# Start-up order of the fused attention and FFN kernel: zero fill of part of the key stack and a constants wait ahead of two SBUF-to-SBUF DMA transposes on the sync queue

A Trainium2 kernel in raw Bass, reviewed for correctness before it was run.

## The reference

~~~python
import numpy as np
import jax
import jax.numpy as jnp
def _softmax(x, axis=-1):
    return jax.nn.softmax(x, axis=axis)
def _gelu(x):
    return jax.nn.gelu(x, approximate=True)
def _silu(x):
    return jax.nn.silu(x)
def _sigmoid(x):
    return jax.nn.sigmoid(x)
def _layernorm(x, axis=-1, eps=1e-05):
    m = jnp.mean(x, axis=axis, keepdims=True)
    v = jnp.var(x, axis=axis, keepdims=True)
    return (x - m) / jnp.sqrt(v + eps)
def _scatter_add(tgt, idx, src, axis=0):
    return tgt.at[idx].add(src)
def _segment_sum(src, seg, n):
    return jax.ops.segment_sum(src, seg, n)
kernel_name = 'mk_seq_postln_d1_jaxref_r4_934021'
def setup_inputs(seed: int=0):
    np.random.seed(seed)
    _w = jnp.asarray
    def _L0_attn_setup():
        import jax, jax.numpy as jnp
        import numpy as np
        B, T, D_MODEL = (2, 256, 256)
        H, DEPTH = (8, 5)
        DH = D_MODEL // H
        key = jax.random.key(seed)
        k_x, k_wp, k_bp, k_wv, k_wo = jax.random.split(key, 5)
        x = jax.random.normal(k_x, (B, T, D_MODEL), dtype=jnp.float32)
        Wp = jax.random.normal(k_wp, (D_MODEL, H * DEPTH), dtype=jnp.float32) * 0.02
        bp = jnp.zeros((H * DEPTH,), dtype=jnp.float32)
        Wv = jax.random.normal(k_wv, (D_MODEL, D_MODEL), dtype=jnp.float32) * 0.02
        Wo = jax.random.normal(k_wo, (D_MODEL, D_MODEL), dtype=jnp.float32) * 0.02
        return {'x': x, 'Wp': Wp, 'bp': bp, 'Wv': Wv, 'Wo': Wo}
    _L0_attn_in = _L0_attn_setup()
    def _L0_ffn_setup():
        import jax, jax.numpy as jnp
        import numpy as np
        DIM = 256
        HIDDEN = 768
        SCALE = 1.0 / 127.0
        def _dequant(w_int, dtype):
            return w_int.astype(dtype) * jnp.asarray(SCALE, dtype)
        key = jax.random.key(seed)
        k_x, k_g, k_u, k_d = jax.random.split(key, 4)
        x = jax.random.normal(k_x, (4, 512, DIM), dtype=jnp.float32)
        w_gate = jax.random.randint(k_g, (HIDDEN, DIM), -127, 128, dtype=jnp.int32)
        w_up = jax.random.randint(k_u, (HIDDEN, DIM), -127, 128, dtype=jnp.int32)
        w_down = jax.random.randint(k_d, (DIM, HIDDEN), -127, 128, dtype=jnp.int32)
        return {'x': x, 'w_gate': w_gate, 'w_up': w_up, 'w_down': w_down}
    _L0_ffn_in = _L0_ffn_setup()
    _d = {'L0_attn_x': _L0_attn_in['x'], 'L0_attn_Wp': _L0_attn_in['Wp'], 'L0_attn_bp': _L0_attn_in['bp'], 'L0_attn_Wv': _L0_attn_in['Wv'], 'L0_attn_Wo': _L0_attn_in['Wo'], 'L0_ffn_w_gate': _L0_ffn_in['w_gate'], 'L0_ffn_w_up': _L0_ffn_in['w_up'], 'L0_ffn_w_down': _L0_ffn_in['w_down']}
    _x0 = _d['L0_attn_x']
    _d['L0_attn_x'] = jax.random.normal(jax.random.fold_in(jax.random.key(seed), 1), (8, 1024, 256), dtype=_x0.dtype)
    del _x0
    return _d
def reference(L0_attn_x, L0_attn_Wp, L0_attn_bp, L0_attn_Wv, L0_attn_Wo, L0_ffn_w_gate, L0_ffn_w_up, L0_ffn_w_down):
    def _L0_attn_ref(x, Wp, bp, Wv, Wo):
        import jax, jax.numpy as jnp
        import numpy as np
        B, T, D_MODEL = (2, 256, 256)
        H, DEPTH = (8, 5)
        DH = D_MODEL // H
        Bx, Tx, d = x.shape
        paths = jax.nn.sigmoid(x @ Wp + bp)
        paths = paths.reshape(Bx, Tx, H, DEPTH).transpose(0, 2, 1, 3)
        pq = paths[:, :, :, None, :]
        pk = paths[:, :, None, :, :]
        agree = pq * pk + (1.0 - pq) * (1.0 - pk)
        sim = jnp.cumprod(agree, axis=-1).sum(axis=-1) / DEPTH
        mask = jnp.triu(jnp.ones((Tx, Tx), dtype=bool), k=1)
        sim = jnp.where(mask[None, None], -jnp.inf, sim)
        attn = jax.nn.softmax(sim, axis=-1)
        V = (x @ Wv).reshape(Bx, Tx, H, DH).transpose(0, 2, 1, 3)
        ctx = jnp.einsum('bhqk,bhkd->bhqd', attn, V)
        ctx = ctx.transpose(0, 2, 1, 3).reshape(Bx, Tx, d)
        return ctx @ Wo
    def _L0_ffn_ref(x, w_gate, w_up, w_down):
        import jax, jax.numpy as jnp
        import numpy as np
        DIM = 256
        HIDDEN = 768
        SCALE = 1.0 / 127.0
        def _dequant(w_int, dtype):
            return w_int.astype(dtype) * jnp.asarray(SCALE, dtype)
        wg = _dequant(w_gate, x.dtype)
        wu = _dequant(w_up, x.dtype)
        wd = _dequant(w_down, x.dtype)
        gate = jnp.einsum('bsd,hd->bsh', x, wg)
        up = jnp.einsum('bsd,hd->bsh', x, wu)
        h = jax.nn.silu(gate) * up
        return jnp.einsum('bsh,dh->bsd', h, wd)
    x = L0_attn_x
    x = _layernorm(x + _L0_attn_ref(x, L0_attn_Wp, L0_attn_bp, L0_attn_Wv, L0_attn_Wo), axis=-1)
    x = _layernorm(x + _L0_ffn_ref(x, L0_ffn_w_gate, L0_ffn_w_up, L0_ffn_w_down), axis=-1)
    return x
_drawn_inputs = setup_inputs
def setup_inputs(seed=0):
    import zlib
    import numpy as np
    out = dict(_drawn_inputs(seed))
    spreads = {'L0_attn_bp': (0.0, 0.8)}
    factors = {'L0_attn_Wp': 8.0, 'L0_attn_Wv': 4.439, 'L0_attn_Wo': 4.431}
    for name, (base, spread) in spreads.items():
        noise = np.random.default_rng([zlib.crc32(name.encode()), seed]).standard_normal(out[name].shape)
        drawn = base * np.exp(spread * noise) if base else spread * noise
        out[name] = jnp.asarray(drawn.astype(out[name].dtype))
    for name, factor in factors.items():
        out[name] = (out[name] * factor).astype(out[name].dtype)
    return out
~~~

## The kernel before

This version read memory that it had not written, or went out of bounds:

~~~text
RuntimeError: Attempt to read data for sbuf tensor key_stack (id: 14) accessed memory that's uninitialized
~~~

Parts that the change does not touch are left out, as marked.

~~~python
from contextlib import ExitStack
import concourse.bass as bass
from concourse import mybir
P = 128
ALU = mybir.AluOpType
ACT = mybir.ActivationFunctionType
AX = mybir.AxisListType
F32 = mybir.dt.float32
F16 = mybir.dt.float16
BF16 = mybir.dt.bfloat16
I32 = mybir.dt.int32
RMAX = bass.bass_isa.ReduceOp.max
DEPTH = 5
NF = 2 ** DEPTH
QUANT = 1.0 / 127.0
EPS = 1e-5
CH = 512
P_SLOTS = 3
HSLOTS = 3
LAG = 2
def seq_postln_kernel(nc, x, xT, Wp, bp, Wv, Wo, wgT, wuT, wdT, out):
    B, T, D = x.shape
    H = Wp.shape[1] // DEPTH
    DH = D // H
    F = wgT.shape[1]
    NT = T // P
    KD = D // P
    NG = H // 4
    NC = T // CH
    TC = CH // P
    M1 = F // P
    HD = H * DEPTH
    HT = NT // 2
    VZ = D + HD
    assert DH == 32 and NF == 32 and KD == 2 and NG == 2 and NC == 2 and M1 == 6 and NT == 8
    CHUNKS = [(c, g) for c in range(NC) for g in range(NG)]
    STEPS = [(q, c, g, j) for q, (c, g) in enumerate(CHUNKS) for j in range(TC * (c + 1))]
    NS = len(STEPS)
    NQ = len(CHUNKS)
    DIAG = [i for i, (q, c, g, j) in enumerate(STEPS) if j >= TC * c]
    ADD_FROM = {2: 3, 3: 1}
    ADDED = [i for i, (q, c, g, j) in enumerate(STEPS) if q in ADD_FROM and j >= ADD_FROM[q]]
    ADDS = [i for i in ADDED if STEPS[i][3] > ADD_FROM[STEPS[i][0]]]
    NA = len(ADD_FROM)
    LAST = {q: max(i for i, s in enumerate(STEPS) if s[0] == q) for q in range(NQ)}
    GROUP_END = {g: max(i for i, s in enumerate(STEPS) if s[2] == g) + 1 for g in range(NG)}
    GATES = NC * M1
    STACK_DMAS = 4 * 2
# ... lines 49 to 64 left out
    BETWEEN = {
# ... lines 66 to 90 left out
    BATCH_AT = {"stats": 2, "rsqrt": 2, "apply": 2}
    LAST_BETWEEN = {
# ... lines 93 to 104 left out
                + gate_pair(b, 6) + gate_pair(b, 7) + halves(b, 6) + gate_pair(b, 8) + halves(b, 7)
                + gate_pair(b, 9) + halves(b, 8) + gate_pair(b, 10) + halves(b, 9) + gate_pair(b, 11) + halves(b, 10)
                + halves(b, 11) + norm(1, b, 0) + [("apply", 1, b, 0), ("store", b, 0)]
                + [step for s in range(2) for step in down(b, 1, s)
                   + [("stats_half", b, 1, s), ("apply_half", b, 1, s), ("store_half", b, 1, s)]])
    def between(b, i):
        found = []
        for what, *n in (LAST_BETWEEN if b == B - 1 and i in LAST_BETWEEN else BETWEEN)[i]:
            at = BATCH_AT.get(what, 1) - 1
            n[at] += b
            if 0 <= n[at] < B and (what not in ("load_x", "load_xT") or n[at] > 0):
                found += [(what, *n)]
        return found
    def first_projections():
        plan = [("scale",)]
        for h in range(2):
            plan += vz(0, *range(HT * h, HT * (h + 1))) + [("bias", 0, h), ("squash", 0, h), ("features", 0, h)]
        for c in range(NC):
            for g in range(NG):
                plan += turn_f(0, g, c)
        plan += [("phi_store", 0, 0), ("stack", 0, 0), ("phi_store", 0, 1), ("load_xT", 1)]
        return plan
    def attention(s):
        b, i = divmod(s, NS)
        plan = []
        if b < B:
            plan += [("scores", b, i), ("exps", b, i)]
            if i in DIAG:
                plan += [("mask", b, i)]
            if s == 0:
                plan += [("weights",)]
        if s >= 1 and (s - 1) % NS in ADDS and s <= B * NS:
            plan += [("sum", *divmod(s - 1, NS))]
        plan += between(b, i)
        if LAG <= s < B * NS - 1:
            b, i = divmod(s - LAG, NS)
            plan += [("weigh", b, i)] + [("normalise", b, q) for q in range(NQ) if LAST[q] == i]
        return plan
    PLAN = first_projections()
    for s in range(B * NS):
        PLAN += attention(s)
    ENDING = len(PLAN)
    PLAN += ending()
    FIRST_GATE = min(n for n, e in enumerate(PLAN) if e[0] == "gate")
    MISC, misc_uses, turn = {}, [0] * 6, 0
    for at, (what, *n) in enumerate(PLAN):
        if what in ("scale", "vz", "turn_f", "project", "turn_x1", "gate", "up", "down"):
            k = turn % (2 if at < ENDING else 6)
            MISC[(what, *n)] = (k, misc_uses[k])
            misc_uses[k] += 1
            turn += 1
    TURNS = {tuple(n): at for at, n in enumerate([n for what, *n in PLAN if what == "turn_f"])}
    NORM = {tuple(n): at for at, n in enumerate([n for what, *n in PLAN if what == "stats"])}
    with ExitStack() as ctx:
        def sb(name, shape, dt):
            return ctx.enter_context(nc.sbuf_tensor(name, shape, dt))
        def sem(name):
            return ctx.enter_context(nc.semaphore(name))
        xT_sb = sb("xT_sb", [P, KD, T], F32)
        x_sb = sb("x_sb", [P, NT, D], F32)
        vz_sb = sb("vz_sb", [P, 2, NT, VZ], F32)
        z_sb = sb("z_sb", [P, NT, HD], F32)
        u_sb = sb("u_sb", [P, NT * H, DEPTH], F32)
        feat = sb("feat", [P, NT * H, NF], F32)
        phi_hi = sb("phi_hi", [P, NG, T], F16)
        phi_lo = sb("phi_lo", [P, NG, T], F16)
        key_stack = sb("key_stack", [P, H, T], F16)
        query_stack = sb("query_stack", [P, H, T], F16)
        probs = sb("probs", [P, P_SLOTS, 4, CH], F32)
        ctxT = sb("ctxT", [P, NG, CH], F32)
        ctx_raw = sb("ctx_raw", [P, CH], F32)
        den_turned = sb("den_turned", [P, CH // 32, 32], F32)
        den_recip = sb("den_recip", [P, CH // 32, 1], F32)
        den_inv = sb("den_inv", [P, CH], F32)
        acc = sb("acc", [P, 4, CH], F32)
        x1 = sb("x1", [P, NT, D], F32)
        x1T_hi = sb("x1T_hi", [P, KD, T], F16)
        x1T_lo = sb("x1T_lo", [P, KD, T], F16)
        WN = KD * F
        HB = M1 * CH // 2
        work = sb("work", [P, 2 * HB + (2 + 2 + HSLOTS) * CH], F32)
        hid_hi = work[:, 0:HB].bitcast(F16).rearrange("p (m n) -> p m n", m=M1)
        hid_lo = work[:, HB:2 * HB].bitcast(F16).rearrange("p (m n) -> p m n", m=M1)
        tanh_g = work[:, 2 * HB:2 * HB + 2 * CH].rearrange("p (s n) -> p s n", s=2)
        gated = work[:, 2 * HB + 2 * CH:2 * HB + 4 * CH].rearrange("p (s n) -> p s n", s=2)
        hid = work[:, 2 * HB + 4 * CH:2 * HB + (4 + HSLOTS) * CH].rearrange("p (s n) -> p s n", s=HSLOTS)
        w_int = [work[:, n * WN:(n + 1) * WN].bitcast(I32) for n in range(3)]
        w_rest = work[:, 3 * WN:4 * WN]
        wvp_sb = sb("wvp_sb", [P, KD, VZ], F32)
        bp_sb = sb("bp_sb", [P, HD], F32)
        wo_sb = sb("wo_sb", [P, KD, D], F32)
        w_parts = sb("w_parts", [P, 3, 3, WN], BF16)
        ident = sb("ident", [P, P], F32)
        ones = sb("ones", [P, 32], F32)
        scale_row = sb("scale_row", [1, P], F32)
        feat_scale = sb("feat_scale", [P, 1], F32)
        neg_half = sb("neg_half", [P, TC], F32)
        bn = sb("bn", [P, TC, 6], F32)
        mv = sb("mv", [P, TC, 2], F32)
        var_eps = sb("var_eps", [P, TC], F32)
        rstd = sb("rstd", [P, TC], F32)
        w_max = sb("w_max", [P, 4], F32)
        w_gmax = sb("w_gmax", [P, 4], F32)
        rest_max = sb("rest_max", [P, 3], F32)
        w_one = sb("w_one", [P, 2], F32)
        w_prod = sb("w_prod", [P, 1], F32)
        w_inv = sb("w_inv", [P, 1], F32)
        hid_scale = sb("hid_scale", [P, 1], F32)
        out_scale = sb("out_scale", [P, 1], F32)
        wide = sb("wide", [1, 1], I32)
        slot = [ctx.enter_context(nc.psum_tensor(f"slot{n}", [P, 2, CH], F32)) for n in range(2)]
        ctx_ps = ctx.enter_context(nc.psum_tensor("ctx_ps", [P, CH], F32))
        den_ps = ctx.enter_context(nc.psum_tensor("den_ps", [P, CH], F32))
        misc = [ctx.enter_context(nc.psum_tensor(f"misc{n}", [P, CH], F32)) for n in range(2)]
        misc += [slot[n][:, k, :] for n in range(2) for k in range(2)]
        xT_in = sem("xT_in")
        x_in = sem("x_in")
        weights_in = sem("weights_in")
        ints_in = sem("ints_in")
        wo_in = sem("wo_in")
        phi_stored = [sem(f"phi{g}_stored") for g in range(NG)]
        stacks_in = [sem(f"stacks{g}_in") for g in range(NG)]
        out_stored = [sem(f"out{c}_stored") for c in range(NC)]
        ident_ready = sem("ident_ready")
        consts_ready = sem("consts_ready")
        scale_ready = sem("scale_ready")
        misc_filled = [sem(f"misc{n}_filled") for n in range(6)]
        misc_drained = [sem(f"misc{n}_drained") for n in range(6)]
        slot_filled = [sem(f"slot{n}_filled") for n in range(2)]
        slot_drained = [sem(f"slot{n}_drained") for n in range(2)]
        z_ready = sem("z_ready")
        u_ready = sem("u_ready")
        feat_ready = sem("feat_ready")
        phi_hi_ready = sem("phi_hi_ready")
        masked = sem("masked")
        pv_done = sem("pv_done")
        ctx_out = sem("ctx_out")
        den_out = sem("den_out")
        summed = sem("summed")
        acc_used = sem("acc_used")
        den_recip_ready = sem("den_recip_ready")
        den_inv_ready = sem("den_inv_ready")
        ctxT_ready = sem("ctxT_ready")
        bn_ready = sem("bn_ready")
        mv_ready = sem("mv_ready")
        var_ready = sem("var_ready")
        rstd_ready = sem("rstd_ready")
        ln_done = sem("ln_done")
        x1T_hi_ready = sem("x1T_hi_ready")
        tanh_ready = sem("tanh_ready")
        gated_ready = sem("gated_ready")
        hid_hi_ready = sem("hid_hi_ready")
        hid_lo_ready = sem("hid_lo_ready")
        split_step = sem("split_step")
        w_max_ready = sem("w_max_ready")
        w_gmax_ready = sem("w_gmax_ready")
        ffn_scale_step = sem("ffn_scale_step")
        weights_split = sem("weights_split")
        phi_dram = nc.dram_tensor("phi_dram", (2, H * NF, T), F16, kind="Internal").ap()
        x_v = x.rearrange("b (t p) d -> b p t d", p=P)
        xT_v = xT.rearrange("b (k p) t -> b p k t", p=P)
        out_v = out.rearrange("b (t p) d -> b p t d", p=P)
        block = ctx.enter_context(nc.Block())
        @block.sync
        def _(sp):
            def load_xT(b):
                k, n = MISC["vz", b - 1, NT - 1]
                sp.wait_ge(misc_filled[k], n + 1)
                sp.dma_start(xT_sb[:, :, :], xT_v[b, :, :, :]).then_inc(xT_in, 16)
            def load_x(b):
                k, n = MISC["project", b - 1, 1, 1]
                sp.wait_ge(misc_drained[k], n + 1)
                sp.dma_start(x_sb[:, :, :], x_v[b, :, :, :]).then_inc(x_in, 16)
            def phi_store(b, g):
                for c in range(NC):
                    k, n = MISC["turn_f", b, g, c]
                    sp.wait_ge(misc_drained[k], n + 1)
                if b >= 1:
                    sp.wait_ge(stacks_in[g], 16 * STACK_DMAS * b)
                for r, part in enumerate((phi_hi, phi_lo)):
                    sp.dma_start(phi_dram[r, g * P:(g + 1) * P, :], part[:, g, :]).then_inc(phi_stored[g], 16)
            def stack(b, g):
                if b >= 1:
                    sp.wait_ge(slot_filled[1], NS * (b - 1) + GROUP_END[g])
                sp.wait_ge(phi_stored[g], 16 * 2 * (b + 1))
                for q in range(4):
                    for dest, r in ((key_stack, q // 2), (query_stack, q % 2)):
                        sp.dma_start(dest[32 * q:32 * q + 32, 4 * g:4 * g + 4, :],
                                     phi_dram[r, g * P:(g + 1) * P, :].rearrange("(h p) n -> p h n", p=NF))\
                            .then_inc(stacks_in[g], 16)
            def store_half(b, c, s):
                sp.wait_ge(ln_done, TC * len(NORM) + 2 * (s + 1))
                tiles = slice(TC * c + 2 * s, TC * c + 2 * s + 2)
                sp.dma_start(out_v[b, :, tiles, :], x1[:, tiles, :]).then_inc(out_stored[c], 16)
            def store(b, c):
                sp.wait_ge(ln_done, TC * (NORM[1, b, c] + 1))
                sp.dma_start(out_v[b, :, TC * c:TC * (c + 1), :],
                             x1[:, TC * c:TC * (c + 1), :]).then_inc(out_stored[c], 16)
            sp.dma_start(xT_sb[:, :, :], xT_v[0, :, :, :]).then_inc(xT_in, 16)
            tr = sem("tr")
            for k in range(2):
                sp.dma_start(x1T_hi[:, k, 0:128], key_stack[:, 0, k*128:(k+1)*128], transpose=True).then_inc(tr, 16)
            sp.wait_ge(tr, 32)
            sp.dma_start(wvp_sb[:, :, 0:D], Wv.rearrange("(k p) n -> p k n", p=P)).then_inc(weights_in, 16)
            sp.dma_start(wvp_sb[:, :, D:VZ], Wp.rearrange("(k p) n -> p k n", p=P)).then_inc(weights_in, 16)
            sp.dma_start(bp_sb[:, :], bp.rearrange("(a n) -> a n", a=1).partition_broadcast(P)).then_inc(weights_in, 16)
            for n, w in enumerate((wgT, wuT)):
                sp.dma_start(w_int[n].rearrange("p (k n) -> p k n", k=KD),
                             w.rearrange("(k p) n -> p k n", p=P)).then_inc(ints_in, 16)
            sp.dma_start(w_int[2].rearrange("p (m n) -> p m n", m=M1),
                         wdT.rearrange("(m p) n -> p m n", p=P)).then_inc(ints_in, 16)
            sp.dma_start(wo_sb[:, :, :], Wo.rearrange("(k p) n -> p k n", p=P)).then_inc(wo_in, 16)
            sp.dma_start(x_sb[:, :, :], x_v[0, :, :, :]).then_inc(x_in, 16)
            for what, *n in PLAN:
                if what == "load_xT":
                    load_xT(*n)
                elif what == "load_x":
                    load_x(*n)
                elif what == "phi_store":
                    phi_store(*n)
                elif what == "stack":
                    stack(*n)
                elif what == "store":
                    store(*n)
                elif what == "store_half":
                    store_half(*n)
            for c in range(NC):
                sp.wait_ge(out_stored[c], 16 * (B + (c == NC - 1)))
        @block.gpsimd
        def _(pool):
            pool.memset(ident[:, :], 0.0).then_inc(ident_ready, 1)
            pool.memset(neg_half[:, :], -0.5).then_inc(consts_ready, 1)
            pool.memset(ones[:, :], 1.0).then_inc(consts_ready, 1)
            pool.wait_ge(ident_ready, 1)
            pool.affine_select(out=ident[:, :], in_=ident[:, :], compare_op=ALU.not_equal, fill=1.0,
                               base=0, pattern=[[-1, P]], channel_multiplier=1).then_inc(ident_ready, 1)
            def mask(b, i):
                q, c, g, j = STEPS[i]
                off = P * j - CH * c
                s = NS * b + i
                for p in range(2):
                    pool.wait_ge(slot_drained[p], s + 1)
                tile = probs[:, s % P_SLOTS, :, off:off + P]
                pool.affine_select(out=tile, in_=tile, compare_op=ALU.is_ge, fill=0.0, base=0,
                                   pattern=[[0, 4], [1, P]], channel_multiplier=-1).then_inc(masked, 1)
            def rsqrt(ln, b, c):
                pool.wait_ge(var_ready, NORM[ln, b, c] + 1)
                pool.tensor_tensor(rstd[:, :], var_eps[:, :], neg_half[:, :], ALU.pow).then_inc(rstd_ready, 1)
            def rsqrt_half(b, c, s):
                pool.wait_ge(var_ready, len(NORM) + s + 1)
                cols = slice(2 * s, 2 * s + 2)
                pool.tensor_tensor(rstd[:, cols], var_eps[:, cols], neg_half[:, cols], ALU.pow).then_inc(rstd_ready, 1)
            def hidden_lo(b, n):
                pool.wait_ge(hid_hi_ready, GATES * b + n + 1)
                pool.tensor_tensor(hid_lo[:, n % M1, :], hid[:, n % HSLOTS, :],
                                   hid_hi[:, n % M1, :], ALU.subtract).then_inc(hid_lo_ready, 1)
            for what, *n in PLAN:
                if what == "mask":
                    mask(*n)
                elif what == "rsqrt":
                    rsqrt(*n)
                elif what == "stats_half":
                    rsqrt_half(*n)
                elif what == "hid_lo":
                    hidden_lo(*n)
                elif what == "weights":
                    pool.wait_ge(w_max_ready, 4)
                    pool.partition_all_reduce(w_gmax[:, :], w_max[:, :], P, RMAX).then_inc(w_gmax_ready, 1)
        @block.scalar
        def _(act):
            def vz_out(b, t):
                k, n = MISC["vz", b, t]
                act.wait_ge(misc_filled[k], n + 1)
                act.activation(vz_sb[:, b % 2, t, :], misc[k][:, 0:VZ], ACT.Copy).then_inc(misc_drained[k], 1)
            def squash(b, h):
                act.wait_ge(z_ready, 2 * b + h + 1)
                act.activation(u_sb[:, HT * H * h:HT * H * (h + 1), :].rearrange("p a d -> p (a d)"),
                               z_sb[:, HT * h:HT * (h + 1), :].rearrange("p t n -> p (t n)"),
                               ACT.Tanh, scale=0.5).then_inc(u_ready, 1)
            def phi_high(b, g, c):
                k, n = MISC["turn_f", b, g, c]
                act.wait_ge(misc_filled[k], n + 1)
                if b == 0 and g == 0 and c == 0:
                    act.wait_ge(scale_ready, 1)
                if b >= 1 and c == 0:
                    act.wait_ge(phi_stored[g], 16 * 2 * b)
                act.activation(phi_hi[:, g, CH * c:CH * (c + 1)], misc[k][:, :], ACT.Copy,
                               scale=feat_scale[:, 0:1]).then_inc(phi_hi_ready, 1)
            def exps(b, i):
                q, c, g, j = STEPS[i]
                off = max(P * j - CH * c, 0)
                s = NS * b + i
                if s >= P_SLOTS:
                    act.wait_ge(pv_done, s - P_SLOTS + 1)
                    b2, i2 = divmod(s - P_SLOTS, NS)
                    if i2 in ADDED:
                        i2 += i2 not in ADDS
                        act.wait_ge(summed, len(ADDS) * b2 + ADDS.index(i2) + 1)
                for p in range(2):
                    act.wait_ge(slot_filled[p], s + 1)
                    act.activation(probs[:, s % P_SLOTS, 2 * p:2 * p + 2, off:CH],
                                   slot[p][:, :, off:CH], ACT.Exp).then_inc(slot_drained[p], 1)
            def x1_high(b, c, k2):
                k, n = MISC["turn_x1", b, c, k2]
                act.wait_ge(misc_filled[k], n + 1)
                act.activation(x1T_hi[:, k2, CH * c:CH * (c + 1)], misc[k][:, :],
                               ACT.Copy).then_inc(x1T_hi_ready, 1)
            def gate_tanh(b, n):
                k, u = MISC["gate", b, n]
                act.wait_ge(misc_filled[k], u + 1)
                act.activation(tanh_g[:, n % 2, :], misc[k][:, :], ACT.Tanh,
                               scale=0.5 * QUANT).then_inc(tanh_ready, 1)
            def hidden_hi(b, n):
                k, u = MISC["up", b, n]
                act.wait_ge(misc_drained[k], u + 1)
                act.activation(hid_hi[:, n % M1, :], hid[:, n % HSLOTS, :], ACT.Copy).then_inc(hid_hi_ready, 1)
            for what, *n in PLAN:
                if what == "vz_out":
                    vz_out(*n)
                elif what == "squash":
                    squash(*n)
                elif what == "phi":
                    phi_high(*n)
                elif what == "exps":
                    exps(*n)
                elif what == "split_x1":
                    x1_high(*n)
                elif what == "tanh":
                    gate_tanh(*n)
                elif what == "hid_hi":
                    hidden_hi(*n)
        @block.vector
        def _(dve):
            def bias_add(b, h):
                for t in (HT * (h + 1) - 2, HT * (h + 1) - 1):
                    k, n = MISC["vz", b, t]
                    dve.wait_ge(misc_drained[k], n + 1)
                dve.tensor_tensor(z_sb[:, HT * h:HT * (h + 1), :], vz_sb[:, b % 2, HT * h:HT * (h + 1), D:VZ],
                                  bp_sb[:, :].rearrange("p (a n) -> p a n", a=1).to_broadcast([P, HT, HD]),
                                  ALU.add).then_inc(z_ready, 1)
            def features(b, h):
                rows = slice(HT * H * h, HT * H * (h + 1))
                dve.wait_ge(u_ready, 2 * b + h + 1)
                for m in range(DEPTH):
                    w = 2 ** m
                    if m >= 1:
                        dve.wait_ge(feat_ready, DEPTH * (2 * b + h) + m)
                    dve.tensor_tensor(feat[:, rows, w:2 * w], feat[:, rows, 0:w],
                                      u_sb[:, rows, m:m + 1].to_broadcast([P, HT * H, w]),
                                      ALU.mult).then_inc(feat_ready, 1)
            def phi_low(b, g, c):
                k, n = MISC["turn_f", b, g, c]
                cols = slice(CH * c, CH * (c + 1))
                dve.wait_ge(phi_hi_ready, TURNS[b, g, c] + 1)
                dve.scalar_tensor_tensor(out=phi_lo[:, g, cols], in0=misc[k][:, :],
                                         scalar=feat_scale[:, 0:1], in1=phi_hi[:, g, cols],
                                         op0=ALU.mult, op1=ALU.subtract).then_inc(misc_drained[k], 1)
            def add_up(b, i):
                q, c, g, j = STEPS[i]
                off = max(P * j - CH * c, 0)
                s = NS * b + i
                own = probs[:, s % P_SLOTS, :, off:CH]
                count = len(ADDS) * b + ADDS.index(i)
                if i in DIAG:
                    dve.wait_ge(masked, len(DIAG) * b + DIAG.index(i) + 1)
                else:
                    for p in range(2):
                        dve.wait_ge(slot_drained[p], s + 1)
                if j == ADD_FROM[q] + 1:
                    used = NA * b + list(ADD_FROM).index(q)
                    if used:
                        dve.wait_ge(acc_used, used)
                    dve.tensor_tensor(acc[:, :, :], probs[:, (s - 1) % P_SLOTS, :, :], own, ALU.add).then_inc(summed, 1)
                else:
                    dve.wait_ge(summed, count)
                    dve.tensor_tensor(acc[:, :, off:CH], acc[:, :, off:CH], own, ALU.add).then_inc(summed, 1)
            def normalise(b, q):
                c, g = CHUNKS[q]
                Q = NQ * b + q
                dve.wait_ge(pv_done, NS * b + LAST[q] + 1)
                if q in ADD_FROM:
                    dve.wait_ge(acc_used, NA * b + list(ADD_FROM).index(q) + 1)
                if Q >= 1:
                    dve.wait_ge(ctxT_ready, Q)
                dve.tensor_copy(ctx_raw[:, :], ctx_ps[:, :]).then_inc(ctx_out, 1)
                dve.transpose(den_turned[:, :, :].rearrange("p a n -> p (a n)"), den_ps[:, :]).then_inc(den_out, 1)
                dve.wait_ge(den_out, Q + 1)
                dve.reciprocal(den_recip[:, :, :], den_turned[:, :, 0:1]).then_inc(den_recip_ready, 1)
                dve.wait_ge(den_recip_ready, Q + 1)
                dve.transpose(den_inv[:, :].rearrange("p (a n) -> p a n", n=32),
                              den_recip[:, :, :].to_broadcast([P, CH // 32, 32])).then_inc(den_inv_ready, 1)
                dve.wait_ge(den_inv_ready, Q + 1)
                dve.wait_ge(ctx_out, Q + 1)
                dve.tensor_tensor(ctxT[:, g, :], ctx_raw[:, :], den_inv[:, :], ALU.mult)\
                    .then_inc(ctxT_ready, 1)
            def residual(b, c, s):
                k, n = MISC["project", b, c, s]
                t = TC * c + 2 * s
                if s == 0:
                    dve.wait_ge(x_in, 16 * (b + 1))
                    if b >= 1:
                        dve.wait_ge(out_stored[c], 16 * b)
                dve.wait_ge(misc_filled[k], n + 1)
                dve.tensor_tensor(x1[:, t:t + 2, :], misc[k][:, :].rearrange("p (t n) -> p t n", t=2),
                                  x_sb[:, t:t + 2, :], ALU.add).then_inc(misc_drained[k], 1)
            def ffn_residual(b, c, s):
                k, n = MISC["down", b, c, s]
                t = TC * c + 2 * s
                dve.wait_ge(misc_filled[k], n + 1)
                dve.scalar_tensor_tensor(out=x1[:, t:t + 2, :].rearrange("p t n -> p (t n)"),
                                         in0=misc[k][:, :], scalar=out_scale[:, 0:1],
                                         in1=x1[:, t:t + 2, :].rearrange("p t n -> p (t n)"),
                                         op0=ALU.mult, op1=ALU.add).then_inc(misc_drained[k], 1)
            def stats(ln, b, c):
                done = NORM[ln, b, c]
                if done >= 1:
                    dve.wait_ge(ln_done, TC * done)
                for s in range(TC // 2):
                    k, n = MISC[("project", "down")[ln], b, c, s]
                    dve.wait_ge(misc_drained[k], n + 1)
                    for t in (2 * s, 2 * s + 1):
                        dve.bn_stats(bn[:, t, :], x1[:, TC * c + t, :]).then_inc(bn_ready, 1)
                dve.wait_ge(bn_ready, TC * (done + 1))
                for t in range(TC):
                    dve.bn_aggr(mv[:, t, :], bn[:, t, :]).then_inc(mv_ready, 1)
                dve.wait_ge(mv_ready, TC * (done + 1))
                dve.tensor_scalar(var_eps[:, :], mv[:, :, 1], EPS, None, ALU.add).then_inc(var_ready, 1)
            def stats_half(b, c, s):
                done = len(NORM)
                k, n = MISC["down", b, c, s]
                dve.wait_ge(misc_drained[k], n + 1)
# ... lines 536 to 581 left out
            def constants():
                dve.memset(feat[:, :, 0:1], 1.0)
                row = scale_row[:, :].rearrange("a (h f) -> a h f", h=4)
                for m in range(DEPTH + 1):
                    c_m = sum(2.0 ** -l for l in range(max(m, 1), DEPTH + 1)) / DEPTH
                    lo, hi = (0, 1) if m == 0 else (2 ** (m - 1), 2 ** m)
                    ins = dve.memset(row[:, :, lo:hi], c_m ** 0.5)
                ins.then_inc(consts_ready, 1)
                k, n = MISC["scale",]
                dve.wait_ge(misc_filled[k], n + 1)
# ... lines 592 to 670 left out
        def _(pe):
# ... lines 672 to 678 left out
            def scale():
                pe.wait_ge(consts_ready, 3)
                pe.wait_ge(ident_ready, 2)
                k, _ = MISC["scale",]
# ... lines 683 to 701 left out
            def scores(b, i):
# ... lines 703 to 707 left out
                for p in range(2):
                    if s >= 1:
                        pe.wait_ge(slot_drained[p], s)
                    for k in range(2):
                        h = 4 * g + 2 * p + k
                        mm = pe.matmul(slot[p][:, k, off:CH], key_stack[:, h, P * j:P * (j + 1)],
                                       query_stack[:, h, CH * c + off:CH * (c + 1)], start=True, stop=True)
                    mm.then_inc(slot_filled[p], 1)
# ... lines 716 to 816 left out
_OUTS = [((8, 1024, 256), 'float32')]
def kernel(L0_attn_x, L0_attn_Wp, L0_attn_bp, L0_attn_Wv, L0_attn_Wo, L0_ffn_w_gate, L0_ffn_w_up, L0_ffn_w_down):
# ... lines 819 to 831 left out
    for name, a in lay.items():
        a = _np.ascontiguousarray(a)
        arrays[f"in_{name}_dram"] = a
        args.append(nc.dram_tensor(f"in_{name}_dram", a.shape, _mybir.dt.from_np(a.dtype), kind="ExternalInput").ap())
    for i, (shape, dtype) in enumerate(_OUTS):
        dt = _mybir.dt.from_np(_np.dtype(dtype))
        args.append(nc.dram_tensor(f"out_{i}_dram", shape, dt, kind="ExternalOutput").ap())
# ... lines 839 to 842 left out
~~~

## The change

The kernel issues two crossbar DMA transposes from the sync queue at start-up, each moving a 128 by 128 fp16 block of `key_stack` into `x1T_hi`. This version has GpSimd zero head 0 of `key_stack` as its first instruction, so that the transposes read defined data. The sync engine waits for the constants semaphore before it issues them. The rest of the pipeline runs as before and later overwrites both buffers with real values.

~~~diff
--- before.py
+++ after.py
@@ -301,8 +301,9 @@
                 sp.dma_start(out_v[b, :, TC * c:TC * (c + 1), :],
                              x1[:, TC * c:TC * (c + 1), :]).then_inc(out_stored[c], 16)
             sp.dma_start(xT_sb[:, :, :], xT_v[0, :, :, :]).then_inc(xT_in, 16)
             tr = sem("tr")
+            sp.wait_ge(consts_ready, 3)
             for k in range(2):
                 sp.dma_start(x1T_hi[:, k, 0:128], key_stack[:, 0, k*128:(k+1)*128], transpose=True).then_inc(tr, 16)
             sp.wait_ge(tr, 32)
             sp.dma_start(wvp_sb[:, :, 0:D], Wv.rearrange("(k p) n -> p k n", p=P)).then_inc(weights_in, 16)
@@ -331,8 +332,9 @@
             for c in range(NC):
                 sp.wait_ge(out_stored[c], 16 * (B + (c == NC - 1)))
         @block.gpsimd
         def _(pool):
+            pool.memset(key_stack[:, 0, :], 0.0)
             pool.memset(ident[:, :], 0.0).then_inc(ident_ready, 1)
             pool.memset(neg_half[:, :], -0.5).then_inc(consts_ready, 1)
             pool.memset(ones[:, :], 1.0).then_inc(consts_ready, 1)
             pool.wait_ge(ident_ready, 1)
~~~

## The check

The check is the build for the chip, then a run in the instruction-level simulator with its race detector on. The run must end, and the outputs must be finite and agree with the reference within bounds. The ways it can end:

A. it passes
B. a data race: two accesses to the same memory (SBUF, PSUM or DRAM) that nothing orders, a PSUM bank conflict among them
C. a semaphore race: a wait that different increments can meet, or an increment or clear that is not ordered with a wait and can change what the wait sees
D. deadlock or hang: instructions wait on each other for ever, whether the build finds the cycle, the simulator stops, or the run times out
E. NaN or inf turns up in an output or on the way
F. wrong values: finite, but they differ from the reference by more than the check allows
G. a read of memory that was never written or still holds another tile's data, or an access out of bounds
H. the build refuses the kernel: no space, an operand or instruction that the hardware rules do not allow, or a check of the builder such as low-precision accumulation
I. the chip stops the program with an error

## The review, before the run

**The zero fill against the transposes.** `pool.memset(key_stack[:, 0, :], 0.0)` covers all 128 partitions and 1024 columns of head 0. The transposes read `key_stack[:, 0, k*128:(k+1)*128]`, which is columns 0 to 255 of that head. Every byte read is therefore written, and the earlier uninitialised read is closed if the order holds.

**What orders them.** The memset carries no increment of its own. SP waits with `sp.wait_ge(consts_ready, 3)`. The visible increments are `neg_half` (1), `ones` (1) and the last `row` memset in `constants()` (1). The sum is exactly 3, and PE's `scale` waits for the same 3. No proper subset meets the wait, so both Pool increments must have landed.

Both come after the key memset in Pool order. Per the Trainium skill's GPSIMD page, an instruction completes only when all eight cores are done. Each core takes its instructions in order. Completion of `neg_half` or `ones` thus implies completion of the key memset. The page's warning concerns a following Pool instruction that reads another core's partitions, which is not this case.

The kernel already leans on the same rule elsewhere. In `constants()` only the final memset has `ins.then_inc(consts_ready, 1)`, yet PE consumes the whole row. In `scores` only the second matmul of a pair increments `slot_filled`. A detector that refused this rule for Pool alone would report a race here. This is the place that deserves the least trust.

**Deadlock.** SP now stops before loading `wvp_sb`, `bp_sb`, the integer weights, `wo_sb` and `x_sb`. Pool's memsets wait for nothing. In `constants()` the increment precedes `dve.wait_ge(misc_filled[k], n + 1)`, and that fill needs only `consts_ready` and `ident_ready`. `("scale",)` is first in `PLAN`. A cycle would need DVE to wait on an SP load before `constants()`. The vector dispatch loop is not shown, but nothing visible suggests that.

**`tr` counts.** Two transposes add 16 each, and `sp.wait_ge(tr, 32)` needs both in full. No intermediate value is used. Their destinations, `x1T_hi[:, 0, 0:128]` and `x1T_hi[:, 1, 0:128]`, are disjoint.

**Reuse of `key_stack`.** `stack(0, 0)` rewrites heads 0 to 3 from the same SP program, after the waits on `consts_ready` and `tr`. Both the memset and the transposing reads are finished by then. `stack` writes all 128 partitions of those heads before `scores` uses them, so the zeros do not survive.

**Reuse of `x1T_hi`.** ACT overwrites it in `x1_high` for every `c` and `k2`. The chain is the `tr` wait, then the SP weight loads, then `weights_in`, PE's projections, `misc_filled` and ACT. The stub's zeros lie in columns 0 to 127 of each `k`, and the `c = 0` writes replace them. Numerics are unchanged.

**DMA transpose rules.** The issuer is SP, so this is HWDGE. The dtype is fp16, there are 128 partitions, and the destination is SBUF. Within their tensors the source offsets are 0 and 256 bytes and the destination offsets 0 and 2048, all multiples of 32. Both transposes are on one stream, so the two-stream corruption does not apply. The `xT_sb` load in flight is an ordinary DMA.

**Build.** The earlier version reached a simulator read error on `key_stack`, so the transposes and the late `sem("tr")` had passed the build. The additions are an fp16 SBUF memset and a wait. There is no new allocation and PSUM is untouched.

**Semaphore races.** `consts_ready` is never cleared and ends at 3. `tr` has one waiter at its full count.

**What remains.** The omitted DVE and PE lines, and the simulator's handling of an SBUF-source transpose past the read, cannot be closed from the text.

Chances: A 0.76, B 0.09, C 0.01, D 0.04, E 0.01, F 0.03, G 0.02, H 0.03, I 0.01.

Forecast: A

## The result

The version passed the check.

## Why

The earlier version stopped in the simulator with `Attempt to read data for sbuf tensor key_stack (id: 14) accessed memory that's uninitialized`. Among the shown lines, the only early readers of `key_stack` are the two transposes. The diff adds only a fill and a wait, and that run got past the build, so the transposes themselves had already been accepted there.

**The bytes read.** `pool.memset(key_stack[:, 0, :], 0.0)` writes 128 partitions and columns 0 to 1023 of head 0. The sources `key_stack[:, 0, k*128:(k+1)*128]` end at column 255, so every byte read is defined. A fill of columns 0 to 127 alone would leave the `k = 1` source unwritten (not run).

**The order of fill and read.** The fill raises no semaphore. It is the first Pool instruction, followed by the `neg_half` and `ones` memsets, each adding 1 to `consts_ready`. DVE's `ins.then_inc(consts_ready, 1)` is the third increment in the shown lines. `sp.wait_ge(consts_ready, 3)` therefore needs both Pool increments.

Each Q7 core finishes its share of an instruction before it starts the next, and an instruction completes only when all eight cores are done. A later Pool increment therefore covers the fill. The race detector raised nothing on this.

A wait for 1 could be met by DVE alone, and the transposes could then read unwritten memory (not run). A wait for 2 would still need one Pool increment, so by counting it would still cover the fill, but different increments could meet it, which the check lists as a semaphore race (not run). Moving the fill below the `ones` memset would leave no counted Pool increment after it (not run).

**No cycle.** In code order, SP's wait stands before the weight loads, and Pool and DVE hold the increments. Pool's four memsets wait for nothing. In `constants()` the increment precedes `dve.wait_ge(misc_filled[k], n + 1)`. Had that increment come after a wait on data SP has yet to load, SP and DVE would wait on each other (not run). The DVE dispatch is left out above, but the run ended, so no such wait blocks it.

**Reuse of both buffers.** `sp.wait_ge(tr, 32)` takes the full count of both transposes. `stack(0, 0)` comes later in the same SP program, so it cannot overwrite `key_stack` while it is being read. It then replaces all of heads 0 to 3 before `scores` reads them.

`x1_high` on ACT later overwrites `x1T_hi`. The link there is indirect: SP loads `wvp_sb` only after the wait on `tr`, and the projections that lead to `turn_x1` need those weights. PE's wait lines are left out above, but no race was reported.

**What the evidence does not settle.** The fill and the wait were added together, and neither was run alone. The transposes move zeros, and both destination blocks are overwritten later. The pass therefore shows that the build and the simulator accept them and their order, but not that the transpose puts elements in the right places.

## On a chip

No chip run is shown. By the Trainium skill's GPSIMD engine page, a Pool instruction completes when all eight cores are done, which supports relying on the later memsets' increments to cover the fill. The placement of the transposed elements stays untested on a chip too, because the code moves only zeros and then overwrites them.

## The review in hindsight

The forecast was right. The deciding step was the count "The sum is exactly 3", joined to the observation that both Pool increments "come after the key memset in Pool order", which turned an increment-free memset into an ordered write. Checking that the `constants()` increment precedes its wait closed the visible deadlock path.

It named the uncounted memset as the least trusted place and supported it with the same pattern in `constants()` and `scores`. Those two are DVE and PE cases, so they are analogies. The Pool case rests on the completion rule that the review also cited.

One gap is real. The review noted that "the zeros do not survive" but did not conclude that the check therefore cannot judge what the transposes produce. The forecast does not depend on that.

## What to carry to other kernels

When an early read of unwritten memory is repaired with a fill on another engine, check that the fill covers every byte read and that the reader's wait cannot be met without an increment carried by the fill itself or by a later instruction of the same engine whose completion implies the fill's; an increment on a later nop or DMA, with no wait that covers the fill and no drain of that engine before it, does not show that. List all the increments of a shared semaphore and ask whether some subset that excludes the filling engine reaches the count. When a wait is added ahead of loads, check that none of the awaited increments depends on those loads. A pass with constant data that is later overwritten shows that the build and the simulator accept the instructions and their order; it does not test the placement of the values moved.
